# A change to a kernel

A Trainium2 kernel in raw Bass for eight cores. Each change is traced through the code before it is run; then its result is given, and at the end why.

## The inputs

The reference program's inputs, by name, type and shape, before any split over the cores:

~~~text
x: float32 [4, 256, 128]
ctx_1024: float32 [4, 512, 128]
L0_attn_wq: float32 [128, 8, 128]
L0_attn_wk: float32 [128, 8, 128]
L0_attn_wv: float32 [128, 8, 128]
L0_attn_wo: float32 [8, 128, 128]
L0_xattn_cos: float32 [512, 32]
L0_xattn_sin: float32 [512, 32]
L0_xattn_ln_lat_g: float32 [128]
L0_xattn_ln_lat_b: float32 [128]
L0_xattn_ln_ctx_g: float32 [128]
L0_xattn_ln_ctx_b: float32 [128]
L0_xattn_Wq: float32 [128, 1024]
L0_xattn_Wkv: float32 [128, 2048]
L0_xattn_Wo: float32 [1024, 128]
L0_xattn_bo: float32 [128]
L0_ffn_ln1_w: float32 [128]
L0_ffn_ln1_b: float32 [128]
L0_ffn_ln2_w: float32 [128]
L0_ffn_ln2_b: float32 [128]
L0_ffn_Wqkv: float32 [128, 384]
L0_ffn_bqkv: float32 [384]
L0_ffn_Wo: float32 [128, 128]
L0_ffn_bo: float32 [128]
L0_ffn_gate_W: float32 [128, 8]
L0_ffn_fc1_w: float32 [8, 512, 128]
L0_ffn_fc1_b: float32 [8, 512]
L0_ffn_fc2_w: float32 [8, 128, 512]
L0_ffn_fc2_b: float32 [8, 128]
~~~

## The kernel

This version passes the check below. Parts that the changes do not touch are left out, as marked.

~~~python
from collections import namedtuple
from contextlib import ExitStack
import numpy as np
import concourse.bass as bass
from concourse import mybir
F32 = mybir.dt.float32
F32R = mybir.dt.float32r
BF16 = mybir.dt.bfloat16
U32 = mybir.dt.uint32
ALU = mybir.AluOpType
ACT = mybir.ActivationFunctionType
AX = mybir.AxisListType
CORES = 8
P = 128
D = 128
B, S = 4, 256
NT = S // P
SC = 512
CT = SC // P
AH = 8
XH, XD = 16, 64
XQ = XH // 4
XS = 2 * XQ
FH, FD = 16, 8
FG = FH // 4
E, FF = 8, 512
FT = FF // P
EPS = 1e-5
MASKED = -1e30
CLIP_LO, CLIP_HI = float(np.exp(np.float32(-11.0))), float(np.exp(np.float32(11.0)))
C_ID, C_MASK, C_IOTA, C_LOW = 0, P, 3 * P, 3 * P + E
N_CONST = C_LOW + 2
V_CTX, V_LAT, V_LN1, V_LN2, V_BQ, V_BK = 0, 2, 4, 6, 8, 8 + FG
N_VEC = V_BK + FG
W1, W2, WB = 0, FF, 2 * FF
N_EXP = 2 * FF + FT
Norm = namedtuple("Norm", "raw stats eps rstd out stat mv r n")
Norm2 = namedtuple("Norm2", "sum raw stats eps rstd out first stat mv v r")
def wait(eng, sem, n):
    if n > 0:
        eng.wait_ge(sem, n)
def build_program(nc, a, out):
    with ExitStack() as ctx:
        build(nc, ctx, a, out)
def build(nc, ctx, a, out):
    def sb(name, shape, dt=F32):
        return ctx.enter_context(nc.sbuf_tensor(name, shape, dt))
    def sem(name):
        return ctx.enter_context(nc.semaphore(name))
    def sems(text):
        return [sem(n) for n in text.split()]
    PS = ctx.enter_context(nc.psum_tensor("PS", [P, 8, 512], F32))
    def bank(i):
        return PS[:, i, :]
    def mm3(pe, o, w_hi, w_lo, m_hi, m_lo, start=True, stop=True):
        pe.matmul(o, w_hi, m_hi, start=start, stop=False)
        pe.matmul(o, w_hi, m_lo, start=False, stop=False)
        return pe.matmul(o, w_lo, m_hi, start=False, stop=stop)
    def keep_clock(pe, n, o):
        for _ in range(n):
            pe.matmul(o, idle[:, 0:P], idle[:], start=True, stop=True)
    idle = sb("idle", [P, 512], BF16)
    const = sb("const", [P, N_CONST])
    ident = const[:, C_ID:C_ID + P]
    ident16 = sb("ident16", [P, P], BF16)
    mask16 = sb("mask16", [P, 4, P], BF16)
    vec = sb("vec", [P, N_VEC])
    qk_bias = sb("qk_bias", [P, 2, FG])
    low_bias = sb("low_bias", [P, 2, FG])
    euler = sb("euler", [P, 1])
    rows = sb("rows", [P, 3, D])
    half = sb("half", [P, CT])
    warm = sb("warm", [P, CT])
    zero = sb("zero", [P, 1])
    c_mean = sb("c_mean", [P, CT])
    x_tok = sb("x_tok", [P, NT, D])
    resid = sb("resid", [P, NT, D])
    x1 = sb("x1", [P, NT, D])
    x2 = sb("x2", [P, NT, D])
    norm = sb("norm", [P, NT, D])
    ctx_tok = sb("ctx_tok", [P, CT, D])
    xT = sb("xT", [P, S])
    xT_hi, xT_lo = sb("xT_hi", [P, S], F32R), sb("xT_lo", [P, S], F32R)
    cT = sb("cT", [P, SC])
    cT_hi, cT_lo = sb("cT_hi", [P, SC], F32R), sb("cT_lo", [P, SC], F32R)
# ... lines 86 to 105 left out
    xw_hi, xw_lo = sb("xw_hi", [P, 2048], F32R), sb("xw_lo", [P, 2048], F32R)
    xwq = sb("xwq", [P, XH * XD])
    xv = sb("xv", [P, CT, XH, 2, 32])
    qS = sb("qS", [P, 2, 2 * S])
    ones = sb("ones", [P, 32])
    xs = sb("xs", [P, 2, 4, S])
    xs_b = sb("xs_b", [P, 4, S])
    k_term = xs[:, 1].rearrange("p (a i) n -> p a (i n)", a=2)
    xrd = sb("xrd", [P, S])
    OT = v_sb[:].rearrange("p t (u n) -> p (t u) n", n=S)
    x_wo = sb("x_wo", [P, 2 * XQ, D])
    f_wqk = sb("f_wqk", [P, 2 * FG * P])
    f_wv = sb("f_wv", [P, D])
    f_wo = sb("f_wo", [P, FG, D])
    fT = sb("fT", [P, S])
    f_hi, f_st = sb("f_hi", [P, FG, 3 * P], F32R), sb("f_st", [P, FG, 3 * P], F32R)
    fv = xv[:].rearrange("p t h a d -> p (t h a d)")[:, 0:NT * FH * 32]\
        .rearrange("p (t h d) -> p t h d", t=NT, h=FH)
    fs = arena_x[:, 0:2048].rearrange("p (b h n) -> p b h n", b=2, h=4)
    fpT = arena_x[:, 2048:4096].rearrange("p (b j n) -> p b j n", b=2, j=8)
    fmx, fden, frd = (sb(n, [P, 2, 4]) for n in ("fmx", "fden", "frd"))
    foT = sb("foT", [P, 2, P])
    gate_w = sb("gate_w", [P, E])
    fc2_b = sb("fc2_b", [E, D])
    x3 = sb("x3", [P, 1, D])
    res3 = sb("res3", [P, D])
    n3 = sb("n3", [P, 1, D])
    nT = sb("nT", [P, P])
    gl, top, topf, gw, g1, g2, gates = (sb(n, [P, w]) for n, w in (
        ("gl", E), ("top", 8), ("topf", 2), ("gw", 4), ("g1", E), ("g2", E), ("gates", E)))
    topi = sb("topi", [P, 8], U32)
# ... lines 137 to 146 left out
    LATE = 16 * 8
    def norm_of(name, n):
        return Norm(*(sem(f"{name}_{s}") for s in ("raw", "stats", "eps", "rstd", "out")),
                    sb(f"{name}_stat", [P, n, 6]), sb(f"{name}_mv", [P, n, 2]),
                    sb(f"{name}_r", [P, n]), n)
    def norm2_of(name):
        return Norm2(*(sem(f"{name}_{s}") for s in ("sum", "raw", "stats", "eps", "rstd", "out", "first")),
                     sb(f"{name}_stat", [P, NT, 6]), sb(f"{name}_mv", [P, NT, 2]),
                     sb(f"{name}_v", [P, 2, NT]), sb(f"{name}_r", [P, 2, NT]))
    ln_c, ln_3, ln_o = (norm_of(*x) for x in (("lnc", CT), ("ln3", 1), ("lno", 1)))
    ln_1, ln_2 = norm2_of("ln1"), norm2_of("ln2")
    def ln_stats(dve, ln, src):
        for t in range(ln.n):
            dve.bn_stats(ln.stat[:, t, :], src[:, t, :]).then_inc(ln.raw, 1)
        for t in range(ln.n):
            dve.wait_ge(ln.raw, t + 1)
            dve.bn_aggr(ln.mv[:, t, :], ln.stat[:, t, :]).then_inc(ln.stats, 1)
        dve.wait_ge(ln.stats, ln.n)
        dve.tensor_scalar(ln.r[:], ln.mv[:, :, 1], EPS, None, ALU.add).then_inc(ln.eps, 1)
    def ln_rstd(pool, ln):
        pool.wait_ge(ln.eps, 1)
        pool.tensor_tensor(ln.r[:], ln.r[:], half[:, 0:ln.n], ALU.pow).then_inc(ln.rstd, 1)
    def ln_apply(dve, ln, src, dst):
        dve.wait_ge(ln.rstd, 1)
        for t in range(ln.n):
            dve.tensor_scalar(dst[:, t, :], src[:, t, :], ln.mv[:, t, 0:1], ln.r[:, t:t + 1],
                              ALU.subtract, ALU.mult).then_inc(ln.out, 1)
    def ln2_stats(dve, ln, src):
        for t in range(NT):
            dve.wait_ge(ln.sum, t + 1)
            dve.bn_stats(ln.stat[:, t, :], src[:, t, :]).then_inc(ln.raw, 1)
        for t in range(NT):
            dve.wait_ge(ln.raw, t + 1)
            dve.bn_aggr(ln.mv[:, t, :], ln.stat[:, t, :]).then_inc(ln.stats, 1)
        dve.wait_ge(ln.stats, NT)
        dve.tensor_scalar(ln.v[:, 0, :], ln.mv[:, :, 1], 1.0 + EPS, EPS * EPS, ALU.mult, ALU.add).then_inc(ln.eps, 1)
        dve.tensor_scalar(ln.v[:, 1, :], ln.mv[:, :, 1], EPS, None, ALU.add).then_inc(ln.eps, 1)
    def ln2_rstd(pool, ln, i):
        pool.wait_ge(ln.eps, i + 1)
        pool.tensor_tensor(ln.r[:, i, :], ln.v[:, i, :], half[:, 0:NT], ALU.pow).then_inc(ln.rstd, 1)
    def ln2_apply(dve, ln, i, src, dst, tiles, done):
        dve.wait_ge(ln.rstd, i + 1)
        for t in range(tiles):
            dve.tensor_scalar(dst[:, t, :], src[:, t, :], ln.mv[:, t, 0:1], ln.r[:, i, t:t + 1],
                              ALU.subtract, ALU.mult).then_inc(done, 1)
    p_warm, p_mask, p_xT, p_idle, p_half, p_zero = sems("p_warm p_mask p_xT p_idle p_half p_zero")
    a_whi, a_wlo, a_whi2, a_wlo2, a_W, a_wvhi, a_wvlo, a_V, a_vsb = sems(
# ... lines 194 to 200 left out
    x_Q, x_qT, x_S, x_exp, x_clip, x_s2, x_O, x_D, x_rd, x_on, x_Y = sems(
        "x_Q x_qT x_S x_exp x_clip x_s2 x_O x_D x_rd x_on x_Y")
    f_wq, f_qb, f_lb, f_T, f_act, f_QK, f_V, f_hid, f_std, f_zero, f_vsb, m2_x2b = sems(
        "f_wq f_qb f_lb f_T f_act f_QK f_V f_hid f_std f_zero f_vsb m2_x2b")
    g_S, g_max, g_exp, g_rd, g_prob, g_PT, g_pTa, g_pTv, g_O, g_oT, g_Y = sems(
        "g_S g_max g_exp g_rd g_prob g_PT g_pTa g_pTv g_O g_oT g_Y")
# ... lines 207 to 209 left out
    KV = [("key", 0, 0), ("key", 0, 1), ("key", 1, 0), ("key", 1, 1), ("value", 0, 0), ("value", 0, 1),
          ("value", 0, 2), ("key", 2, 0), ("value", 0, 3), ("key", 2, 1), ("value", 1, 0), ("value", 1, 1),
          ("key", 3, 0), ("value", 1, 2), ("key", 3, 1), ("value", 1, 3)]
    KV_BANK = [2] * 7 + [7, 0, 1, 2, 0, 7, 0, 2, 0]
    KV_MID = {8: 6, 9: 8}
    KV_END = {2: 0, 3: 1, 4: 2, 5: 3, 6: 4, 7: 5, 8: 7, 9: 9, 10: 10}
    KV_NORM, KV_LATE = range(11, 15), range(15, 16)
    KV_DVE = [j for j, (kind, n, _) in enumerate(KV) if kind == "key" and n >= 2]
    KV_ACT = [j for j in range(len(KV)) if j not in KV_DVE]
    XK, XV = 0, 1024
    XW_CHUNKS = [XK, XK + 512, XV, XV + 512]
    POOL_ROPE = {4: ((0, 0), (0, 1)), 5: ((0, 2),), 6: ((0, 3), (0, 4)), 7: ((0, 5), (1, 0)), 8: ((1, 1),),
                 9: ((1, 2), (1, 3)), 10: ((1, 4), (1, 5))}
    POOL_XW = {1: 0, 3: 1, 5: 2, 8: 3}
    def out_bank(n):
        return (7, 2)[n % 2]
    def query_place(n, part):
        return (1 - part, 0) if n == 0 else (1, part * S)
    def kv_columns(j):
        kind, n, part = KV[j]
        return slice(XK + 256 * n + P * part, XK + 256 * n + P * part + P) if kind == "key" else \
            slice(XV + 512 * n, XV + 512 * n + 512)
    IDLE_START, IDLE_LN2, IDLE_T, IDLE_S, IDLE_LN3 = 10, 10, 3, 6, 8
    COPY_ACT = (0, 1)
    QK_BANK = (0, 1, 2, 7)
    AW_PARTS = [(0, 256), (256, 512), (512, 1024), (1024, 1536), (1536, 2048)]
    def aw_step(k):
        return {1: 3, 3: 4}.get(k)
    def xw_step(k):
        return {1: 0, 3: 1, 4: 2, 6: 3}.get(k)
    with nc.Block() as block:
        @block.sync
        def _(sp):
            sp.dma_start(xT[:], a["xT"]).then_inc(in_xT, 16)
            def aw_part(c):
                sp.dma_start(aw[:, c * 512:(c + 1) * 512], a["a_w"][c]).then_inc(in_aw[c], 16)
            def xw_part(c):
                cs = slice(c * 512, c * 512 + 512)
                sp.dma_start(xw[:, cs], a["x_w"][:, cs]).then_inc(in_xw[c], 16)
            def wvo_part(g):
                sp.dma_start(awvo[:, g], a["a_wvo"][g]).then_inc(in_wvo[g], 16)
# ... lines 251 to 267 left out
            sp.dma_start(x_wo[:], a["x_wo"]).then_inc(in_late, 16)
            sp.dma_start(f_wqk[:], a["f_wqk"]).then_inc(in_late, 16)
            sp.dma_start(f_wv[:], a["f_wv"]).then_inc(in_late, 16)
            sp.dma_start(f_wo[:], a["f_wo"]).then_inc(in_late, 16)
# ... lines 272 to 280 left out
        def _(pe):
            QK, CB, SB, PT, YB, WV = 0, 2, 3, 5, 6, 7
            def drained(j):
                if j in KV_DVE:
                    pe.wait_ge(x_kprod, KV_DVE.index(j) + 1)
                else:
                    pe.wait_ge(x_kvout, KV_ACT.index(j) + 1)
            def kv_tile(j):
# ... lines 289 to 300 left out
                if KV[j][0] == "key":
                    mm3(pe, bank(KV_BANK[j]), xw_hi[:, ws], xw_lo[:, ws], cT_hi[:], cT_lo[:]).then_inc(x_kv, 1)
                else:
                    t = slice(KV[j][2] * P, KV[j][2] * P + P)
                    mm3(pe, bank(KV_BANK[j]), cT_hi[:, t], cT_lo[:, t], xw_hi[:, ws], xw_lo[:, ws]).then_inc(x_kv, 1)
            def value_output_weights(g):
                pe.wait_ge(in_wvo[g], 16)
                wait(pe, a_vsb, 2 * g)
                for j in range(4):
                    last = pe.matmul(PS[:, WV, j * P:(j + 1) * P], awvo[:, g, 0, j, :], awvo[:, g, 1, j, :],
                                     start=True, stop=True)
                last.then_inc(a_W, 1)
            pe.wait_ge(p_idle, 1)
            keep_clock(pe, IDLE_START, bank(YB))
            for k in range(AH + 4):
                for u in ((0, 1) if k == 0 else (k + 1,)):
                    if u < AH:
                        pe.wait_ge(p_xT, 2)
                        pe.wait_ge(*((a_wlo, min(u + 1, 3)) if u < 4 else (a_wlo2, u // 2 - 1)))
                        wait(pe, a_rot, u - 1)
                        for j in range(2):
# ... lines 322 to 345 left out
                if k in (2, 3, 6, 7):
# ... lines 347 to 349 left out
                    ts = slice(t * P, (t + 1) * P)
                    mm3(pe, bank(WV), xT_hi[:, ts], xT_lo[:, ts], wvo_hi[:], wvo_lo[:]).then_inc(a_V, 1)
                if k in KV_MID:
                    kv_tile(KV_MID[k])
                u = k - 1
                if 0 <= u < AH:
# ... lines 356 to 362 left out
                    pe.matmul(s[:, S:3 * P], q[:, P:S], kk[:, P:S], start=False, stop=True,
                              skip_group_check=True).then_inc(a_S, 1)
                if k == 1:
                    pe.wait_ge(ln_c.out, CT)
# ... lines 367 to 372 left out
            YB, QB, SB = 0, 1, 3
# ... lines 374 to 380 left out
            def queries(n):
                pe.wait_ge(l_act, 1)
                pe.wait_ge(in_late, LATE)
                wait(pe, x_qT, 2 * n)
                wait(pe, x_rd, n - 1)
                for part in range(2):
                    w = (2 * n + part) * P
                    b, c = query_place(n, part)
                    if (n, part) == (0, 1):
                        drained(13)
                    pe.matmul(PS[:, b, c:c + S], xwq[:, w:w + P], lT[:],
                              start=True, stop=True, skip_group_check=True).then_inc(x_Q, 1)
            def scores(s):
                n, j = s // 2, s % 2
# ... lines 395 to 442 left out
            def outputs(n):
                pe.wait_ge(x_kvout, len(KV_ACT))
                for part in range(2):
                    u = 2 * n + part
                    pe.wait_ge(x_on, u + 1)
                    for t in range(NT):
                        last = pe.matmul(PS[:, YB, t * D:(t + 1) * D], OT[:, u, t * P:(t + 1) * P], x_wo[:, u, :],
                                         start=(u == 0 and t == 0), stop=(u == 2 * XQ - 1), skip_group_check=True)
                last.then_inc(x_Y, 1)
            queries(0)
# ... lines 453 to 465 left out
                if s % 2 == 0 and 0 < s < XS:
                    denominators(s // 2 - 1)
                if s % 2 == 1 and s >= 3:
                    outputs((s - 3) // 2)
            outputs(XQ - 1)
            TB, VB, SB, PT, OB, YB = 7, 2, 3, 0, 2, 7
            keep_clock(pe, IDLE_LN2, bank(TB))
            for t in range(NT):
                pe.wait_ge(ln_2.out, t + 1)
                last = pe.transpose(PS[:, TB, t * P:(t + 1) * P], norm[:, t, :], ident)
            last.then_inc(f_T, 1)
            keep_clock(pe, IDLE_T, bank(QK_BANK[0]))
            def group(g):
                pe.wait_ge(f_act, 1)
                pe.wait_ge(f_wq, 1)
                pe.matmul(PS[:, QK_BANK[g], 0:P], f_wqk[:, g * P:(g + 1) * P], fT[:, 0:P], start=True, stop=True)
                pe.matmul(PS[:, QK_BANK[g], P:3 * P], f_wqk[:, (FG + g) * P:(FG + g + 1) * P], fT[:],
                          start=True, stop=True).then_inc(f_QK, 1)
            def group_scores(g, p):
                pe.wait_ge(f_std, g + 1)
                wait(pe, g_exp, 4 * (g - 1) + 2 * p + 2)
                for hh in (2 * p, 2 * p + 1):
                    pe.matmul(PS[:, SB + hh, 0:S], ident16[:], mask16[:, 0:2, :], start=True, stop=False,
                              skip_group_check=True)
                for hh in (2 * p, 2 * p + 1):
                    r = slice(32 * hh, 32 * hh + 32)
                    last = pe.matmul(PS[:, SB + hh, 0:S], f_st[r, g, 0:P], f_st[r, g, P:3 * P],
                                     start=False, stop=True, skip_group_check=True)
                last.then_inc(g_S, 1)
            def group_probs(g, p):
                wait(pe, (g_pTa, g_pTv)[p], g)
                pe.wait_ge(f_std, p + 1)
                pe.wait_ge(g_prob, 2 * g + p + 1)
                for j in range(4):
                    last = pe.transpose(PS[:, PT + p, j * P:(j + 1) * P],
                                        fs[:, g % 2, 2 * p + j // 2, (j % 2) * P:(j % 2 + 1) * P], ident)
                last.then_inc(g_PT, 1)
            for g in range(FG):
                group(g)
            def group_outputs(g):
                pe.wait_ge(f_vsb, 1)
                pe.wait_ge(f_std, FG)
                wait(pe, g_oT, g)
                for hh in range(4):
                    pe.wait_ge((g_pTa, g_pTv)[hh // 2], g + 1)
                    for t in range(NT):
                        last = pe.matmul(PS[32 * hh:32 * hh + 32, OB, 0:P], fv[:, t, 4 * g + hh, :],
                                         fpT[:, g % 2, 2 * hh + t, :], start=(t == 0), stop=(t == NT - 1),
                                         skip_group_check=True)
                last.then_inc(g_O, 1)
            for k in range(FG + 3):
                for p in range(2):
                    if k < FG and (k < 2 or p == 1):
                        group_scores(k, p)
                    if k == FG and p == 1:
                        group_outputs(FG - 2)
                    if 0 <= k - 1 < FG:
                        group_probs(k - 1, p)
                if k == 0:
                    keep_clock(pe, IDLE_S, bank(PT))
                if 2 <= k + 1 < FG:
                    group_scores(k + 1, 0)
                if k == 1:
                    pe.wait_ge(f_std, 3)
                    for t in range(NT):
                        last = pe.matmul(PS[:, VB, t * D:(t + 1) * D], fT[:, t * P:(t + 1) * P], f_wv[:],
                                         start=True, stop=True)
                    last.then_inc(f_V, 1)
                g = k - 3
                if 0 <= g < FG:
                    pe.wait_ge(g_oT, g + 1)
                    pe.matmul(PS[:, YB, 0:D], foT[:, g % 2, :], f_wo[:, g, :], start=(g == 0),
                              stop=(g == FG - 1)).then_inc(g_Y, 1)
                g = k - 2
                if 0 <= g < FG and k != FG:
                    group_outputs(g)
            HB, EB, GB, TB, BB = 0, (2, 3, 7), 4, 5, 6
            keep_clock(pe, IDLE_LN3, bank(TB))
            pe.wait_ge(ln_3.out, 1)
            pe.transpose(PS[:, TB, 0:P], n3[:, 0, :], ident).then_inc(d_T, 1)
            keep_clock(pe, IDLE_T, bank(HB))
            pe.wait_ge(d_nT, 1)
            pe.wait_ge(in_ex, 16 * E)
            for k in range(E + 1):
                if k < E:
                    wait(pe, e_gelu, FT * (k - 1))
                    for f in range(FT):
                        last = pe.matmul(PS[:, HB + k % 2, f * P:(f + 1) * P],
                                         experts[:, k, W1 + f * P:W1 + (f + 1) * P], nT[:], start=True, stop=True)
                    last.then_inc(e_H, 1)
                if k == 0:
                    pe.matmul(PS[:, GB, 0:E], nT[:], gate_w[:], start=True, stop=True).then_inc(d_G, 1)
                if k == 2:
                    pe.wait_ge(d_g, 3)
# ... lines 560 to 570 left out
                if k == 2:
                    pe.wait_ge(d_gTs, 1)
                    pe.matmul(PS[:, BB, 0:D], gT[:], fc2_b[:], start=True, stop=True).then_inc(d_B, 1)
        @block.scalar
        def _(act):
            act.wait_ge(p_half, 1)
            act.activation(warm[:], half[:], ACT.Exp).then_inc(p_warm, 1)
            act.dma_start(const[:], a["const"]).then_inc(in_const, 16)
            act.dma_start(vec[:], a["vec"]).then_inc(in_vec, 16)
            def split_aw(c):
                cs = slice(*AW_PARTS[c])
                act.wait_ge(in_aw[max(c - 1, 0)], 16)
                act.copy(aw_hi[:, cs], aw[:, cs]).then_inc(a_whi2, 1)
# ... lines 584 to 589 left out
            def kv_out(j):
                kind, n, st = KV[j]
                if j in KV_DVE:
                    return
                act.wait_ge(x_kv, j + 1)
                if kind == "key":
                    act.copy(kT[:, n, st, :], bank(KV_BANK[j])).then_inc(x_kvout, 1)
                else:
                    act.copy(xv[:, st, 8 * n:8 * n + 8, :, :],
                             bank(KV_BANK[j]).rearrange("p (h a d) -> p h a d", h=8, a=2)).then_inc(x_kvout, 1)
            CB, SB, PT, WV = 2, 3, 5, 7
            def high_wvo(g):
                act.wait_ge(a_W, g + 1)
                act.copy(wvo_hi[:], bank(WV)).then_inc(a_wvhi, 1)
            split_aw(2)
            act.wait_ge(c_neg, 1)
# ... lines 606 to 608 left out
            for k in range(AH + 3):
# ... lines 610 to 618 left out
                if 0 <= u < AH:
                    act.wait_ge(a_PT, u + 1)
                    wait(act, a_PV, u - 1)
                    act.copy(pT[:, u % 2, :], PS[:, PT, 0:3 * P]).then_inc(a_pT, 1)
                if aw_step(k) is not None:
                    split_aw(aw_step(k))
                if k == 4:
                    high_wvo(1)
                if k in (2, 3, 6, 7):
                    g, t = k // 4, k % 2
                    act.wait_ge(a_V, 2 * g + t + 1)
                    act.copy(v_sb[:, t, g * 512:(g + 1) * 512], bank(WV)).then_inc(a_vsb, 1)
                if k == 0:
                    act.wait_ge(ln_c.rstd, 1)
                    act.wait_ge(p_zero, 1)
                    for t in range(CT):
                        act.wait_ge(c_sub, t + 1)
                        act.activation(ctx_tok[:, t, :], ctx_tok[:, t, :], ACT.Identity, bias=zero[:],
                                       scale=ln_c.r[:, t:t + 1]).then_inc(ln_c.out, 1)
                if k == 1:
                    act.wait_ge(c_T, 1)
                    act.wait_ge(in_vec, 16)
                    act.activation(cT[:], bank(CB), ACT.Identity, bias=vec[:, V_CTX + 1:V_CTX + 2],
                                   scale=vec[:, V_CTX:V_CTX + 1]).then_inc(c_act, 1)
                    act.wait_ge(c_act, 1)
                    act.copy(cT_hi[:], cT[:]).then_inc(c_hi, 1)
# ... lines 645 to 653 left out
            QB, SB = 1, 3
            for j in KV_NORM:
                kv_out(j)
            def queries_copy(n, parts):
                act.wait_ge(x_Q, 2 * n + parts.stop)
                wait(act, x_S, 2 * n - 2)
                w = (parts.stop - parts.start) * S
                b, c = query_place(n, parts.start)
                act.copy(qS[:, n % 2, parts.start * S:parts.stop * S], PS[:, b, c:c + w])\
                    .then_inc(x_qT, parts.stop - parts.start)
            act.wait_ge(l_T, 1)
            act.activation(lT[:], PS[:, QB, 0:S], ACT.Identity, bias=vec[:, V_LAT + 1:V_LAT + 2],
                           scale=vec[:, V_LAT:V_LAT + 1]).then_inc(l_act, 1)
            queries_copy(0, slice(0, 1))
            queries_copy(0, slice(1, 2))
            for s in range(XS):
                for m in range(2):
# ... lines 671 to 673 left out
                        act.wait_ge(x_s2, 2 * (s - 2) + m + 1)
                    act.activation(xp[:, s % 2, 2 * m:2 * m + 2, :, :].rearrange("p i c n -> p (i c n)"),
                                   PS[:, SB + 2 * m:SB + 2 * m + 2, :].rearrange("p a n -> p (a n)"),
                                   ACT.Exp, scale=XD ** -0.5).then_inc(x_exp, 1)
                if s == 0:
                    for j in KV_LATE:
                        kv_out(j)
                    queries_copy(1, slice(0, 2))
                if s % 2 == 1 and 1 < s // 2 + 1 < XQ:
                    queries_copy(s // 2 + 1, slice(0, 2))
            TB, SB, PT, OB = 7, 3, 0, 2
            act.wait_ge(f_T, 1)
            act.activation(fT[:], PS[:, TB, 0:S], ACT.Identity, bias=vec[:, V_LN1 + 1:V_LN1 + 2],
                           scale=vec[:, V_LN1:V_LN1 + 1]).then_inc(f_act, 1)
            def high(g):
                act.wait_ge(f_lb, 2)
                act.wait_ge(f_QK, g + 1)
                for j, cols in enumerate((slice(0, P), slice(P, 3 * P))):
                    act.activation(f_hi[:, g, cols], PS[:, QK_BANK[g], cols], ACT.Identity,
                                   bias=low_bias[:, j, g:g + 1], scale=const[:, C_LOW + j:C_LOW + j + 1])\
                       .then_inc(f_hid, 1)
            for g in range(FG - 1):
                high(g)
            for k in range(FG + 2):
                for p in range(2):
                    if k < FG:
                        for hh in (2 * p, 2 * p + 1):
                            act.wait_ge(g_max, 2 * k + p + 1)
                            wait(act, g_PT, 2 * (k - 1))
                            act.activation(fs[:, k % 2, hh, :], PS[:, SB + hh, 0:S], ACT.Exp,
                                           bias=fmx[:, k % 2, hh:hh + 1], accum_out=fden[:, k % 2, hh:hh + 1])\
                               .then_inc(g_exp, 1)
                    g = k - 1
                    if p == 0 and 0 <= g < FG:
                        act.wait_ge(g_PT, 2 * g + 1)
                        wait(act, g_O, g - 1)
                        act.copy(fpT[:, g % 2, 0:4, :].rearrange("p a b -> p (a b)"), bank(PT)).then_inc(g_pTa, 1)
                    if p == 1 and 0 <= g < FG and g in COPY_ACT:
                        act.wait_ge(g_PT, 2 * g + 2)
                        act.copy(fpT[:, g % 2, 4:8, :].rearrange("p a b -> p (a b)"), bank(PT + 1)).then_inc(g_pTv, 1)
                if k == 0:
                    high(FG - 1)
# ... lines 716 to 721 left out
            HB, TB = 0, 5
            act.wait_ge(d_T, 1)
            act.activation(nT[:], PS[:, TB, 0:P], ACT.Identity, bias=vec[:, V_LN2 + 1:V_LN2 + 2],
                           scale=vec[:, V_LN2:V_LN2 + 1]).then_inc(d_nT, 1)
            for e in range(E):
                wait(act, e_Y, e - 1)
                act.wait_ge(e_H, e + 1)
                for f in range(FT):
                    act.activation(hT[:, e % 2, f, :], PS[:, HB + e % 2, f * P:(f + 1) * P], ACT.Gelu,
                                   bias=experts[:, e, WB + f:WB + f + 1]).then_inc(e_gelu, 1)
                if e == 1:
                    act.wait_ge(d_gT, 1)
                    act.copy(gT[:], PS[0:E, TB, 0:P]).then_inc(d_gTs, 1)
        @block.vector
        def _(dve):
# ... lines 737 to 740 left out
            def low_aw(c):
                cs = slice(*AW_PARTS[c])
                dve.tensor_tensor(aw_lo[:, cs], aw[:, cs], aw_hi[:, cs].bitcast(F32), ALU.subtract)\
                   .then_inc(a_wlo, 1)
# ... lines 745 to 750 left out
            QK, SB, YB, WV = 0, 3, 6, 7
            def key_products(n, part):
                j = KV.index(("key", n, part))
                dve.wait_ge(x_kv, j + 1)
                dve.wait_ge(in_cs, 32)
                raw = bank(KV_BANK[j])
                dve.tensor_tensor(kT[:, n, part, :], raw, x_cos[:], ALU.mult)
                wait(dve, x_ksum, 2 * n - 1 + part if n > 2 else 0)
                dve.tensor_tensor(k_t2[:, part, :], raw, x_sin[:], ALU.mult).then_inc(x_kprod, 1)
            for k in range(AH + 3):
                u = k - 2
# ... lines 762 to 782 left out
                if k == 0:
# ... lines 784 to 786 left out
                    ln_stats(dve, ln_c, ctx_tok)
                    dve.tensor_scalar(c_mean[:], ln_c.mv[:, :, 0], -1.0, None, ALU.mult).then_inc(c_neg, 1)
                if k == 2:
                    dve.wait_ge(c_hi, 1)
# ... lines 791 to 794 left out
                if 0 <= u < AH:
# ... lines 796 to 799 left out
                    for i in range(2):
                        cols = slice(S * i, S + P * i)
                        dve.tensor_scalar(prob[:, u % 2, cols], PS[:, SB + u % 2, cols], rden[:, u % 2, i:i + 1],
                                          None, ALU.mult).then_inc(a_prob, 1)
                if k in (1, 4):
                    dve.wait_ge(a_wvhi, k // 4 + 1)
                    dve.tensor_tensor(wvo_lo[:], bank(WV), wvo_hi[:].bitcast(F32), ALU.subtract).then_inc(a_wvlo, 1)
                if k == AH + 2:
                    key_products(2, 1)
# ... lines 809 to 811 left out
            for t in range(NT):
                dve.tensor_tensor(total[:, t, :], total[:, t, :], x_tok[:, t, :], ALU.add).then_inc(ln_1.sum, 1)
            ln2_stats(dve, ln_1, total)
            ln2_apply(dve, ln_1, 0, total, norm, NT, ln_1.out)
            dve.tensor_copy(resid[:], total).then_inc(l_res, 1)
            YB, QB = 0, 1
            for part in range(2):
                key_products(3, part)
            def clip(s, m):
                dve.wait_ge(x_exp, 2 * s + m + 1)
                p = xp[:, s % 2, 2 * m:2 * m + 2, :, :].rearrange("p i c n -> p (i c n)")
                dve.tensor_scalar(p, p, CLIP_LO, CLIP_HI, ALU.max, ALU.min).then_inc(x_clip, 1)
            def normalise(n, pieces):
                dve.wait_ge(x_D, n + 1)
                dve.reciprocal(xrd[:], PS[:, QB, 0:S]).then_inc(x_rd, 1)
                dve.wait_ge(x_rd, n + 1)
                dve.wait_ge(x_O, 2 * n + 2)
                w = 2 // pieces
                for part in range(0, 2, w):
                    dve.tensor_tensor(OT[:, 2 * n + part:2 * n + part + w, :],
                                      PS[:, out_bank(n), part * S:(part + w) * S]
                                      .rearrange("p (w n) -> p w n", w=w),
                                      xrd[:].unsqueeze(1).to_broadcast([P, w, S]), ALU.mult).then_inc(x_on, w)
            for s in range(XS):
                if s % 2 == 1 and s >= 3:
                    normalise((s - 3) // 2, 1)
                for m in range(2):
                    clip(s, m)
                if s == XS - 2:
                    ln2_apply(dve, ln_1, 1, resid, x1, NT, ln_1.first)
            normalise(XQ - 1, 2)
            dve.wait_ge(x_Y, XQ)
            dve.wait_ge(m_x1b, 1)
            for t in range(NT):
                dve.tensor_tensor(resid[:, t, :], PS[:, YB, t * D:(t + 1) * D], x1[:, t, :], ALU.add)\
                   .then_inc(ln_2.sum, 1)
            ln2_stats(dve, ln_2, resid)
            ln2_apply(dve, ln_2, 0, resid, norm, NT, ln_2.out)
            ln2_apply(dve, ln_2, 1, resid, x2, 1, ln_2.first)
            SB, PT, VB, YB = 3, 0, 2, 7
            def stack(g):
                dve.wait_ge(f_qb, 2)
                dve.wait_ge(f_hid, 2 * g + 2)
                for j, cols in enumerate((slice(0, P), slice(P, 3 * P))):
                    last = dve.scalar_tensor_tensor(f_st[:, g, cols], PS[:, QK_BANK[g], cols],
                                                    qk_bias[:, j, g:g + 1], f_hi[:, g, cols].bitcast(F32),
                                                    ALU.add, ALU.subtract)
                last.then_inc(f_std, 1)
            def group_max(g, p):
                hs = slice(2 * p, 2 * p + 2)
                dve.wait_ge(g_S, 2 * g + p + 1)
                dve.tensor_reduce(fmx[:, g % 2, hs], PS[:, SB + 2 * p:SB + 2 * p + 2, 0:S], AX.X, ALU.max,
                                  negate=True).then_inc(g_max, 1)
            def group_norm(g, p):
                hs = slice(2 * p, 2 * p + 2)
                dve.wait_ge(g_exp, 4 * g + 2 * p + 2)
                dve.reciprocal(frd[:, g % 2, hs], fden[:, g % 2, hs]).then_inc(g_rd, 1)
                dve.wait_ge(g_rd, 2 * g + p + 1)
                for hh in (2 * p, 2 * p + 1):
                    last = dve.tensor_scalar(fs[:, g % 2, hh, :], fs[:, g % 2, hh, :],
                                             frd[:, g % 2, hh:hh + 1], None, ALU.mult)
                last.then_inc(g_prob, 1)
            def values():
                dve.wait_ge(f_V, 1)
                dve.wait_ge(f_zero, 1)
                dve.tensor_tensor(fv[:, :, :, 0:FD],
                                  PS[:, VB, 0:S].rearrange("p (t h d) -> p t h d", t=NT, d=FD),
                                  rows[:, 2, :].rearrange("p (h d) -> p h d", d=FD).unsqueeze(1)
                                  .to_broadcast([P, NT, FH, FD]), ALU.add).then_inc(f_vsb, 1)
            stack(0)
            stack(1)
            for k in range(FG + 1):
                g = k - 1
                if k < FG:
                    group_max(k, 0)
                if 0 <= g:
                    group_norm(g, 1)
                if k < FG:
                    group_max(k, 1)
                if k == 0:
                    stack(2)
                if k == 2:
                    stack(3)
                    values()
                if k < FG:
                    group_norm(k, 0)
                if 0 <= g and g not in COPY_ACT:
                    dve.wait_ge(g_PT, 2 * g + 2)
                    wait(dve, g_O, g - 1)
                    dve.tensor_copy(fpT[:, g % 2, 4:8, :].rearrange("p a b -> p (a b)"), bank(PT + 1))\
                       .then_inc(g_pTv, 1)
            dve.wait_ge(g_Y, FG)
            dve.wait_ge(m2_x2b, 1)
            dve.tensor_tensor(x3[:, 0, :], PS[:, YB, 0:D], resid[:, 0, :], ALU.add).then_inc(d_x3, 1)
            dve.wait_ge(d_x3, 1)
            ln_stats(dve, ln_3, x3)
            ln_apply(dve, ln_3, x3, n3)
            GB, BB, EB = 4, 6, (2, 3, 7)
# ... lines 910 to 918 left out
            dve.wait_ge(d_e, 1)
            dve.tensor_scalar(gw[:, 3:4], gw[:, 1:2], 1.0, None, ALU.add).then_inc(d_w, 1)
            dve.wait_ge(d_w, 2)
            dve.reciprocal(gw[:, 2:3], gw[:, 3:4]).then_inc(d_w, 1)
            dve.wait_ge(d_w, 3)
            dve.tensor_tensor(gw[:, 3:4], gw[:, 1:2], gw[:, 2:3], ALU.mult).then_inc(d_w, 1)
            dve.wait_ge(d_w, 4)
            dve.wait_ge(d_tf, 1)
            for i, g in enumerate((g1, g2)):
                dve.tensor_scalar(g[:], const[:, C_IOTA:C_IOTA + E], topf[:, i:i + 1], gw[:, 2 + i:3 + i],
                                  ALU.is_equal, ALU.mult).then_inc(d_g, 1)
            dve.wait_ge(d_g, 2)
            dve.tensor_tensor(gates[:], g1[:], g2[:], ALU.add).then_inc(d_g, 1)
            dve.wait_ge(d_B, 1)
            dve.wait_ge(d_res, 1)
            dve.tensor_tensor(acc[:, 0, :], PS[:, BB, 0:D], res3[:], ALU.add).then_inc(e_acc, 1)
            for e in range(E):
                dve.wait_ge(e_Y, e + 1)
                dve.wait_ge(e_acc, e + 1)
                dve.scalar_tensor_tensor(acc[:, 0, :], PS[:, EB[e % 3], 0:D], gates[:, e:e + 1], acc[:, 0, :],
                                         ALU.mult, ALU.add).then_inc(e_acc, 1)
            dve.wait_ge(e_acc, E + 1)
            ln_stats(dve, ln_o, acc)
            ln_apply(dve, ln_o, acc, y_out)
        @block.gpsimd
        def _(pool):
            def low_aw(c):
                cs = slice(*AW_PARTS[c])
                pool.wait_ge(a_whi2, c - 1)
                pool.tensor_tensor(aw_lo[:, cs], aw[:, cs], aw_hi[:, cs].bitcast(F32), ALU.subtract)\
                    .then_inc(a_wlo2, 1)
            def key_rope(n, part):
                raw_a, raw_b = kT[:, n, 0, :], kT[:, n, 1, :]
                if part in (0, 1):
                    pool.wait_ge(x_kvout, KV_ACT.index(KV.index(("key", n, part))) + 1)
                    pool.wait_ge(in_cs, 32)
                    wait(pool, x_ksum, 2 * n - part)
                    pool.tensor_tensor(k_term[:, part, :], kT[:, n, part, :], x_sin[:], ALU.mult).then_inc(x_pt, 1)
                elif part in (2, 3):
                    pool.wait_ge(x_pt, 4 * n + part - 1)
# ... lines 959 to 963 left out
            def key_sums(n, which, term):
                if which == 0:
                    pool.tensor_tensor(kT[:, n, 1, :], kT[:, n, 1, :], term[:, 0, :], ALU.add).then_inc(x_ksum, 1)
                else:
                    pool.tensor_tensor(kT[:, n, 0, :], kT[:, n, 0, :], term[:, 1, :], ALU.subtract)\
                        .then_inc(x_ksum, 1)
# ... lines 970 to 975 left out
            for k in range(AH + 3):
                if k == 1:
                    ln_rstd(pool, ln_c)
                if k < AH:
                    pool.wait_ge(a_rot, k + 1)
                    pool.tensor_tensor(rot[:, k % 2, 0, :], rot[:, k % 2, 0, :], rot[:, k % 2, 1, :], ALU.add)\
                        .then_inc(a_sum, 1)
                if k > 0 and aw_step(k) is not None:
                    low_aw(aw_step(k))
                if k in POOL_XW:
# ... lines 986 to 997 left out
            for s in range(XS - 1):
# ... lines 999 to 1001 left out
                for m in range(2):
                    hs = slice(2 * m, 2 * m + 2)
                    pool.wait_ge(x_clip, 2 * s + m + 1)
                    wait(pool, x_D, n - 1 + j)
                    to = xs[:, n % 2, hs, :] if j == 0 else xs_b[:, hs, :]
                    pool.tensor_tensor(to, xp[:, s % 2, hs, 0, :], xp[:, s % 2, hs, 1, :], ALU.add).then_inc(x_s2, 1)
            pool.wait_ge(in_vec, 16)
            pool.wait_ge(in_late, LATE)
            pool.tensor_scalar(f_wqk[:, 0:FG * P], f_wqk[:, 0:FG * P], FD ** -0.5, None, ALU.mult).then_inc(f_wq, 1)
            pool.tensor_scalar(qk_bias[:, 0, :], vec[:, V_BQ:V_BQ + FG], FD ** -0.5, None, ALU.mult).then_inc(f_qb, 1)
            pool.tensor_copy(qk_bias[:, 1, :], vec[:, V_BK:V_BK + FG]).then_inc(f_qb, 1)
            pool.wait_ge(f_qb, 2)
            for j in range(2):
                pool.tensor_scalar(low_bias[:, j, :], qk_bias[:, j, :], const[:, C_LOW + j:C_LOW + j + 1], None,
                                   ALU.mult).then_inc(f_lb, 1)
            pool.wait_ge(ln_1.first, NT)
            pool.wait_ge(in_late, LATE)
            pool.tensor_tensor(x1[:], x1[:], rows[:, 0:1, :].to_broadcast([P, NT, D]), ALU.add).then_inc(m_x1b, 1)
            pool.wait_ge(x_O, XS)
            pool.memset(fv[:], 0.0).then_inc(f_zero, 1)
            for i in range(2):
                ln2_rstd(pool, ln_2, i)
            pool.wait_ge(ln_2.first, 1)
            pool.tensor_tensor(resid[:, 0, :], x2[:, 0, :], rows[:, 1, :], ALU.add).then_inc(m2_x2b, 1)
            ln_rstd(pool, ln_3)
            pool.wait_ge(d_w, 1)
            pool.tensor_tensor(gw[:, 1:2], euler[:], gw[:, 0:1], ALU.pow).then_inc(d_e, 1)
            pool.tensor_tensor(res3[:], x2[:, 0, :], x3[:, 0, :], ALU.add).then_inc(d_res, 1)
            ln_rstd(pool, ln_o)
def constants(h):
    c = np.zeros((P, N_CONST), np.float32)
    c[:, C_ID:C_ID + P] = np.eye(P)
    c[:, C_MASK:C_MASK + P] = np.where(np.arange(P)[:, None] < np.arange(P)[None, :], MASKED, 0.0)
    c[:, C_MASK + P:C_MASK + 2 * P] = 0.0 if h else MASKED
    c[:, C_IOTA:C_IOTA + E] = np.arange(E)
    part = np.arange(P) % 32 // FD
    c[:, C_LOW], c[:, C_LOW + 1] = part % 2, part // 2
    half = D // 2
    freq = np.power(np.float32(10000.0), -np.arange(half, dtype=np.float32) / np.float32(half))
    ang = np.arange(S, dtype=np.float32)[:, None] * freq.astype(np.float32)[None, :]
    cos, sin = np.cos(ang), np.sin(ang)
    root = np.float32(1.0 / D)
    cos = (np.concatenate([cos, cos], 1) * np.sqrt(root)).reshape(NT, P, D)
    sin = (np.concatenate([sin, -sin], 1) * np.sqrt(root)).reshape(NT, P, D)
    rope = np.stack([t[[h, 1 - h]].reshape(S, D).T for t in (cos, sin)], 1).astype(np.float32)
    return c, rope
def kernel(**x):
    import concourse.bacc as bacc
    from concourse.bass_utils import run_bass_kernel_spmd
    x = {k: np.asarray(v) for k, v in x.items()}
    def tiles(v):
        return v.reshape(-1, P, v.shape[-1]).transpose(1, 0, 2)
    wqk = np.concatenate([x["L0_attn_wq"], x["L0_attn_wk"]], 2).reshape(D, 4, 512).transpose(1, 0, 2)
    wkv = x["L0_xattn_Wkv"]
    def halves(w):
        return w.reshape(D, XQ, 4, 2, XD // 2).transpose(0, 1, 3, 2, 4).reshape(D, XH * XD)
# ... lines 1058 to 1067 left out
    shared = {
        "x_cos": np.tile(x["L0_xattn_cos"].T, (4, 1)),
        "x_sin": np.tile(x["L0_xattn_sin"].T, (4, 1)),
        "vec": np.concatenate([np.stack([x["L0_xattn_ln_ctx_g"], x["L0_xattn_ln_ctx_b"],
                                         x["L0_xattn_ln_lat_g"], x["L0_xattn_ln_lat_b"],
                                         x["L0_ffn_ln1_w"], x["L0_ffn_ln1_b"],
# ... lines 1074 to 1090 left out
    for core in range(CORES):
        b, h = divmod(core, 2)
        const, rope = constants(h)
# ... lines 1094 to 1103 left out
    a = {k: nc.dram_tensor("in_" + k, v.shape, mybir.dt.from_np(v.dtype), kind="ExternalInput").ap()
         for k, v in maps[0].items()}
    out = nc.dram_tensor("out_dram", (P, D), F32, kind="ExternalOutput").ap()
# ... lines 1107 to 1111 left out
~~~

## The check

Each version is built for the chip and then run in the instruction-level simulator with its race detector on. The run must end, and the outputs must be finite and agree with the reference within bounds. A version can fail by a data race, a semaphore race, a deadlock, NaN or inf, wrong values, a read of memory that it has not written, or a refusal by the build. The simulator fills memory that was never written with NaN and refuses most reads of bytes that still belong to an earlier tile. The race detector takes semaphore waits and drains, with what follows from them, as order. Queue order serves between TensorE's matmuls and transposes, except in the row-tile case below; on another engine it does not order a compute instruction's write after an earlier compute instruction's read, whatever the distance. It also counts as data races, when nothing orders them, two engines on one PSUM bank and 32-partition quadrant, reads included; two matmuls from different row tiles of one tiling mode into one bank and quadrant; and two Pool instructions in which different Q7 cores both read or both write the same 16 partitions, the cores being counted from each operand's start partition. A wait on an engine's compute instruction covers its earlier compute instructions. Most reads of SBUF or PSUM bytes last written under another tensor's name are refused, padding included.

## Change 1, to the kernel above

~~~diff
--- before.py
+++ after.py
@@ -29,7 +29,8 @@
 MASKED = -1e30
 CLIP_LO, CLIP_HI = float(np.exp(np.float32(-11.0))), float(np.exp(np.float32(11.0)))
 C_ID, C_MASK, C_IOTA, C_LOW = 0, P, 3 * P, 3 * P + E
-N_CONST = C_LOW + 2
+C_FIRST = C_LOW + 2
+N_CONST = C_FIRST + 1
 V_CTX, V_LAT, V_LN1, V_LN2, V_BQ, V_BK = 0, 2, 4, 6, 8, 8 + FG
 N_VEC = V_BK + FG
 W1, W2, WB = 0, FF, 2 * FF
@@ -67,6 +68,7 @@
     vec = sb("vec", [P, N_VEC])
     qk_bias = sb("qk_bias", [P, 2, FG])
     low_bias = sb("low_bias", [P, 2, FG])
+    first_bias = sb("first_bias", [P, 1])
     euler = sb("euler", [P, 1])
     rows = sb("rows", [P, 3, D])
     half = sb("half", [P, CT])
@@ -118,7 +120,8 @@
     f_wv = sb("f_wv", [P, D])
     f_wo = sb("f_wo", [P, FG, D])
     fT = sb("fT", [P, S])
-    f_hi, f_st = sb("f_hi", [P, FG, 3 * P], F32R), sb("f_st", [P, FG, 3 * P], F32R)
+    f_hi, f_st = sb("f_hi", [P, FG - 1, 3 * P], F32R), sb("f_st", [P, FG - 1, 3 * P], F32R)
+    f_q0, f_k0 = sb("f_q0", [P, P]), sb("f_k0", [P, S])
     fv = xv[:].rearrange("p t h a d -> p (t h a d)")[:, 0:NT * FH * 32]\
         .rearrange("p (t h d) -> p t h d", t=NT, h=FH)
     fs = arena_x[:, 0:2048].rearrange("p (b h n) -> p b h n", b=2, h=4)
@@ -229,7 +232,7 @@
         kind, n, part = KV[j]
         return slice(XK + 256 * n + P * part, XK + 256 * n + P * part + P) if kind == "key" else \
             slice(XV + 512 * n, XV + 512 * n + 512)
-    IDLE_START, IDLE_LN2, IDLE_T, IDLE_S, IDLE_LN3 = 10, 10, 3, 6, 8
+    IDLE_START, IDLE_LN2, IDLE_T, IDLE_LN3 = 10, 10, 3, 8
     COPY_ACT = (0, 1)
     QK_BANK = (0, 1, 2, 7)
     AW_PARTS = [(0, 256), (256, 512), (512, 1024), (1024, 1536), (1536, 2048)]
@@ -478,19 +481,23 @@
             def group(g):
                 pe.wait_ge(f_act, 1)
                 pe.wait_ge(f_wq, 1)
-                pe.matmul(PS[:, QK_BANK[g], 0:P], f_wqk[:, g * P:(g + 1) * P], fT[:, 0:P], start=True, stop=True)
+                q_bank = SB + 3 if g == 0 else QK_BANK[g]
+                pe.matmul(PS[:, q_bank, 0:P], f_wqk[:, g * P:(g + 1) * P], fT[:, 0:P], start=True, stop=True)
                 pe.matmul(PS[:, QK_BANK[g], P:3 * P], f_wqk[:, (FG + g) * P:(FG + g + 1) * P], fT[:],
                           start=True, stop=True).then_inc(f_QK, 1)
             def group_scores(g, p):
                 pe.wait_ge(f_std, g + 1)
+                if g == 0:
+                    pe.wait_ge(f_hid, 1)
                 wait(pe, g_exp, 4 * (g - 1) + 2 * p + 2)
                 for hh in (2 * p, 2 * p + 1):
                     pe.matmul(PS[:, SB + hh, 0:S], ident16[:], mask16[:, 0:2, :], start=True, stop=False,
                               skip_group_check=True)
                 for hh in (2 * p, 2 * p + 1):
                     r = slice(32 * hh, 32 * hh + 32)
-                    last = pe.matmul(PS[:, SB + hh, 0:S], f_st[r, g, 0:P], f_st[r, g, P:3 * P],
-                                     start=False, stop=True, skip_group_check=True)
+                    q, kk = (f_q0[r, :], f_k0[r, :]) if g == 0 else \
+                        (f_st[r, g - 1, 0:P], f_st[r, g - 1, P:3 * P])
+                    last = pe.matmul(PS[:, SB + hh, 0:S], q, kk, start=False, stop=True, skip_group_check=True)
                 last.then_inc(g_S, 1)
             def group_probs(g, p):
                 wait(pe, (g_pTa, g_pTv)[p], g)
@@ -500,7 +507,7 @@
                     last = pe.transpose(PS[:, PT + p, j * P:(j + 1) * P],
                                         fs[:, g % 2, 2 * p + j // 2, (j % 2) * P:(j % 2 + 1) * P], ident)
                 last.then_inc(g_PT, 1)
-            for g in range(FG):
+            for g in (0, 1):
                 group(g)
             def group_outputs(g):
                 pe.wait_ge(f_vsb, 1)
@@ -522,7 +529,8 @@
                     if 0 <= k - 1 < FG:
                         group_probs(k - 1, p)
                 if k == 0:
-                    keep_clock(pe, IDLE_S, bank(PT))
+                    group(2)
+                    group(3)
                 if 2 <= k + 1 < FG:
                     group_scores(k + 1, 0)
                 if k == 1:
@@ -686,13 +694,16 @@
             act.activation(fT[:], PS[:, TB, 0:S], ACT.Identity, bias=vec[:, V_LN1 + 1:V_LN1 + 2],
                            scale=vec[:, V_LN1:V_LN1 + 1]).then_inc(f_act, 1)
             def high(g):
-                act.wait_ge(f_lb, 2)
                 act.wait_ge(f_QK, g + 1)
                 for j, cols in enumerate((slice(0, P), slice(P, 3 * P))):
-                    act.activation(f_hi[:, g, cols], PS[:, QK_BANK[g], cols], ACT.Identity,
+                    act.activation(f_hi[:, g - 1, cols], PS[:, QK_BANK[g], cols], ACT.Identity,
                                    bias=low_bias[:, j, g:g + 1], scale=const[:, C_LOW + j:C_LOW + j + 1])\
                        .then_inc(f_hid, 1)
-            for g in range(FG - 1):
+            act.wait_ge(f_lb, 3)
+            act.wait_ge(f_QK, 1)
+            act.activation(f_q0[:], PS[:, SB + 3, 0:P], ACT.Identity, bias=first_bias[:],
+                           scale=const[:, C_FIRST:C_FIRST + 1]).then_inc(f_hid, 1)
+            for g in (1, 2):
                 high(g)
             for k in range(FG + 2):
                 for p in range(2):
@@ -850,11 +861,10 @@
             ln2_apply(dve, ln_2, 1, resid, x2, 1, ln_2.first)
             SB, PT, VB, YB = 3, 0, 2, 7
             def stack(g):
-                dve.wait_ge(f_qb, 2)
-                dve.wait_ge(f_hid, 2 * g + 2)
+                dve.wait_ge(f_hid, 2 * g + 1)
                 for j, cols in enumerate((slice(0, P), slice(P, 3 * P))):
-                    last = dve.scalar_tensor_tensor(f_st[:, g, cols], PS[:, QK_BANK[g], cols],
-                                                    qk_bias[:, j, g:g + 1], f_hi[:, g, cols].bitcast(F32),
+                    last = dve.scalar_tensor_tensor(f_st[:, g - 1, cols], PS[:, QK_BANK[g], cols],
+                                                    qk_bias[:, j, g:g + 1], f_hi[:, g - 1, cols].bitcast(F32),
                                                     ALU.add, ALU.subtract)
                 last.then_inc(f_std, 1)
             def group_max(g, p):
@@ -878,7 +888,9 @@
                                   PS[:, VB, 0:S].rearrange("p (t h d) -> p t h d", t=NT, d=FD),
                                   rows[:, 2, :].rearrange("p (h d) -> p h d", d=FD).unsqueeze(1)
                                   .to_broadcast([P, NT, FH, FD]), ALU.add).then_inc(f_vsb, 1)
-            stack(0)
+            dve.wait_ge(f_qb, 2)
+            dve.wait_ge(f_QK, 1)
+            dve.tensor_scalar(f_k0[:], PS[:, QK_BANK[0], P:3 * P], qk_bias[:, 1, 0:1], None, ALU.add).then_inc(f_std, 1)
             stack(1)
             for k in range(FG + 1):
                 g = k - 1
@@ -1014,6 +1026,8 @@
             for j in range(2):
                 pool.tensor_scalar(low_bias[:, j, :], qk_bias[:, j, :], const[:, C_LOW + j:C_LOW + j + 1], None,
                                    ALU.mult).then_inc(f_lb, 1)
+            pool.tensor_tensor(first_bias[:], qk_bias[:, 0, 0:1], const[:, C_FIRST:C_FIRST + 1], ALU.mult)\
+                .then_inc(f_lb, 1)
             pool.wait_ge(ln_1.first, NT)
             pool.wait_ge(in_late, LATE)
             pool.tensor_tensor(x1[:], x1[:], rows[:, 0:1, :].to_broadcast([P, NT, D]), ALU.add).then_inc(m_x1b, 1)
@@ -1036,6 +1050,7 @@
     c[:, C_IOTA:C_IOTA + E] = np.arange(E)
     part = np.arange(P) % 32 // FD
     c[:, C_LOW], c[:, C_LOW + 1] = part % 2, part // 2
+    c[:, C_FIRST] = part == 0
     half = D // 2
     freq = np.power(np.float32(10000.0), -np.arange(half, dtype=np.float32) / np.float32(half))
     ang = np.arange(S, dtype=np.float32)[:, None] * freq.astype(np.float32)[None, :]
~~~

### Trace

1. Hunks in order.
 - Constants: `C_FIRST = C_LOW + 2`, and `N_CONST` grows by one column.
 - New `first_bias` [P, 1].
 - `f_hi` and `f_st` shrink to FG-1 = 3 groups. New fp32 `f_q0` [P, 128] and `f_k0` [P, 256].
 - `IDLE_S` is removed.
 - PE `group`: for g = 0 the query goes to bank SB + 3.
 - PE `group_scores`: g = 0 adds a wait on `f_hid` and uses the new operands; the others index g - 1.
 - PE calls: groups 0 and 1 come first, and groups 2 and 3 replace `keep_clock` at k = 0.
 - ACT: one activation writes `f_q0`, then `high(1)` and `high(2)`; the `f_lb` wait becomes 3.
 - DVE: `stack` waits for `f_hid` 2g + 1; `f_k0` replaces `stack(0)`.
 - Pool: `first_bias` with a third `f_lb` increment.
 - Host: column `C_FIRST` is `part == 0`.

2. Does the new constant column hold data? `constants` allocates `np.zeros((P, N_CONST))` and fills `c[:, C_FIRST]`. The SBUF tensor is `[P, N_CONST]`, and `act.dma_start(const[:], a["const"])` loads all of it. Pool already reads `C_LOW` columns just before the new instruction, and the same DMA brings both.

3. Bias chain on Pool. `pool.wait_ge(f_qb, 2)` stands ahead of both loop instructions and of the new `tensor_tensor`, so `qk_bias[:, 0, 0:1]` is complete. Both inputs and the output are fp32 [P, 1] in SBUF, which Pool may access. `f_lb` receives 1, 1, 1, and ACT waits for 3 before it reads `first_bias` or `low_bias`. The wait removed from `high` is covered by that earlier wait on the same engine. Pool does not depend on the group phase here, so no cycle arises.

4. Banks of group 0. In the PE block SB is 3 from `TB, VB, SB, PT, OB, YB = 7, 2, 3, 0, 2, 7`, so the query goes to bank 6, columns 0:128. The key goes to bank 0, columns 128:384. ACT has SB = 3 as well and reads `PS[:, SB + 3, 0:P]`, which is bank 6. DVE reads bank 0. Could bank 6 still be read by a cross-attention exp? `group` waits for `f_act`, whose ACT instruction follows every exp, and that wait covers ACT's earlier instructions. Bank 0's residual reads by DVE precede `ln_2.out`, then `f_T`, then `f_act`. Both are ordered.

5. `f_QK` reaches 1 on the key matmul. MATMULs complete in program order by the Trainium skill's TensorE page, so the query in bank 6 is complete too. ACT and DVE then read different banks, which is no collision.

6. Overwriting bank 6: `group_scores(0, 1)` writes banks 5 and 6. It waits for `f_std` 1 and, for g = 0, `f_hid` 1. The first `f_hid` increment is exactly the `f_q0` activation, so ACT's read is over. The same waits order both writes before PE reads `f_q0` and `f_k0`.

7. Counts of `f_hid`: f_q0 gives 1, high(1) gives 3, high(2) gives 5, high(3) gives 7. `stack(g)` waits for 3, 5, 7 at g = 1, 2, 3, which match. `f_std`: f_k0 gives 1, stacks 1, 2 and 3 give 2, 3, 4, so the PE waits `g + 1` (at g = 0 together with `f_hid` 1), 3 and FG keep their meaning. Each semaphore has a single incrementing engine.

8. Can the moved groups deadlock? ACT runs `high(2)` before any exp, and that needs `f_QK` 3. PE reaches `group(2)` after group_scores(0, 0) and (0, 1). Those need `f_std` 1 and `f_hid` 1; their `g_exp` target is 0 or below. `f_k0` needs only `f_QK` 1 and `f_qb` 2. So PE issues groups 2 and 3, ACT continues, and DVE runs `stack(1)` at `f_hid` 3, two maxima at `g_S` 1 and 2, and `stack(2)` at 5. PE's group_scores(1, 0) needs `g_exp` 2, supplied by ACT after `g_max` 1. `high(3)` follows ACT's k = 0 exps and needs `f_QK` 4, already issued. DVE's `stack(3)` at k = 2 then finds 7. PE's group_scores(3, 0) at k = 2 waits for `f_std` 4. DVE needs `g_S` 5 and 6, `g_exp` 8 and `f_V` around it. PE gives group_scores(2, 0) and `f_V` at k = 1 and group_scores(2, 1) in k = 2's inner loop, all before that wait. No cycle.

9. Banks of the moved groups. Group 2 uses bank 2, whose last cross-attention reader was DVE's `normalise(3, 2)`, before `f_act`. Group 3 uses bank 7, whose transposed norm ACT read for `f_act` itself. Later writers: `f_V` into bank 2 waits for `f_std` 3, which follows both readers of group 2, because stack(2) waited for ACT. `g_Y` into bank 7 at k = 3 comes after the `f_std` 4 wait. `group_outputs` into bank 2 waits for `f_vsb`. Ordered throughout.

10. Bank 0 and bank 1 as PT: group_probs waits for `f_std` p + 1. For p = 0 that covers DVE's `f_k0` read; ACT no longer reads bank 0 in this stage. For p = 1 it covers stack(1), itself after high(1). The deleted `keep_clock` carried no wait.

11. Indices: `f_hi[:, g - 1]` and `f_st[:, g - 1]` run over 0..2 in high, stack and scores. No printed line uses index 3. SBUF use falls by 3072 bytes and grows by 1536 plus two small columns.

12. Are the values the same? The old masks give q as hi, lo, hi, lo and k as hi, hi, lo, lo over the four 8-row parts, so the sum of products is the whole q·k; this needs the four parts to be copies. Now `f_q0` is (q + bias) in part 0 and zero elsewhere: scale and `first_bias` carry the same mask. `f_k0` is finite and whole, so the 32-row contraction gives one q·k in fp32. The scaled bias column 0 and the scaled `f_wqk` are kept.

13. Are the score operands legal? Both are fp32 SBUF, K = 32 at starts 0, 32, 64, 96, with N = 256 in one bank. Each head has its own bank, so the row tiles never share one. The mask matmul with `start=True` clears and sets the bits over all partitions, and the fp32 matmul without start adds. `f_k0` is a PSUM-to-SBUF `tensor_scalar` with one per-partition scalar, fine for VectorE.

14. The left-out lines could hide another use of `IDLE_S` or `f_hi`, but nothing printed suggests one. The riskiest new access is the reuse of bank 6 for the query, closed by `pe.wait_ge(f_hid, 1)`. No fault was found, so the forecast is that the version passes.

Verdict before the run: it passes the check (chance of passing: 90 in 100).

### Result

The version passed the check.

## Why change 1 passed

A near version failed with a data race:

~~~text
PsumBankConflict: PSUM bank conflict (core 0): PE WRITE(PS) and the earlier Activation READ(PS) both use PSUM bank 1, partitions 0-31, and nothing orders them: the earlier instruction is Activation instruction #91 and engine PE is only synchronized with Activation instructions through #89.
Prior Instruction I-1410 : ACT Activation out=[dt.float32r@f_hi_set+128:[[1152, 128], [1, 256]]] in=[dt.float32@PS_set+640:[[4096, 128], [1, 256]], dt.float32@low_bias_set+5:[[8, 128], [1, 1]], dt.float32@const_set+393:[[395, 128], [1, 1]], 0] func=ActivationFunctionType.Identity  update:S[f_hid]++1
[cut]
~~~

From that version to this one:

~~~diff
--- before.py
+++ after.py
@@ -233,5 +233,5 @@
         return slice(XK + 256 * n + P * part, XK + 256 * n + P * part + P) if kind == "key" else \
             slice(XV + 512 * n, XV + 512 * n + 512)
-    IDLE_START, IDLE_LN2, IDLE_T, IDLE_S, IDLE_LN3 = 10, 10, 3, 6, 8
+    IDLE_START, IDLE_LN2, IDLE_T, IDLE_LN3 = 10, 10, 3, 8
     COPY_ACT = (0, 1)
     QK_BANK = (0, 1, 2, 7)
@@ -532,5 +532,4 @@
                     group(2)
                     group(3)
-                    keep_clock(pe, IDLE_S, bank(PT + 1))
                 if 2 <= k + 1 < FG:
                     group_scores(k + 1, 0)
~~~

The weak place is PSUM bank 1 at `k == 0`. `high(1)` reads it on ACT and `stack(1)` reads it on DVE, since `QK_BANK[1]` is 1. By then PE has taken only `f_std` 1 and `pe.wait_ge(f_hid, 1)`, which cover `f_k0` and `f_q0`, not `high(1)`.

The near version also issued `keep_clock(pe, IDLE_S, bank(PT + 1))` there: writes to bank 1 with no wait. Its message names Activation #91. Input `PS_set+640` is bank 1 at column 128, and `low_bias_set+5` is j = 1, g = 1, so this is the second activation of `high(1)`. PE was ordered only through #89, likely the `f_q0` activation two before it.

This version drops that call. Groups 2 and 3 at the same place write banks 2 and 7. The next write to bank 1 is `group_probs(0, 1)`, after `pe.wait_ge(f_std, p + 1)` with value 2. `stack(1)` gives that after waiting for `f_hid` 3, so both readers are done; the `g_prob` wait for 2 also implies it.

The kernel before the change clocked bank 0 there, after `f_std` 1, and its `stack(0)` had waited for `f_hid` 2. The deciding rule, two engines on one PSUM bank and quadrant with nothing ordering them, comes from the message and the check; the Trainium skill's PSUM page calls the same pairing a hardware error.

The trace in hindsight. The forecast was right. Step 10 decided it: bank 1 is first rewritten after `f_std` 2, which includes `high(1)` and `stack(1)`. One phrase there is false: "ACT no longer reads bank 0 in this stage". ACT still copies `bank(PT)`, bank 0, into `fpT` after `g_PT`; only its read of group 0's projection is gone, so the conclusion about the first rewrite stands. The recounts of `f_hid` (1, 3, 5, 7), `f_std` (1 to 4), the banks and the byte sizes hold. Step 2 leans on a wait for the const load that is not printed, and step 14 on left-out lines. The pass settles these in the simulator, with the order of groups 2 and 3 and the fp32 operands of group 0. The chip was not run.

To carry over. When projection matmuls are split and moved, check every remaining PE write in between, clock-keeping matmuls included, against the readers of that PSUM bank on other engines and the exact semaphore count PE has taken by then.
